# Tail of the last group: final expert output per tile, combine and second-norm statistics pipelined, output stored in two halves

A Trainium2 kernel in raw Bass, reviewed for correctness before it was run.

## The reference

~~~python
import numpy as np
import jax
import jax.numpy as jnp
def _softmax(x, axis=-1):
    return jax.nn.softmax(x, axis=axis)
def _gelu(x):
    return jax.nn.gelu(x, approximate=True)
def _silu(x):
    return jax.nn.silu(x)
def _sigmoid(x):
    return jax.nn.sigmoid(x)
def _layernorm(x, axis=-1, eps=1e-05):
    m = jnp.mean(x, axis=axis, keepdims=True)
    v = jnp.var(x, axis=axis, keepdims=True)
    return (x - m) / jnp.sqrt(v + eps)
def _scatter_add(tgt, idx, src, axis=0):
    return tgt.at[idx].add(src)
def _segment_sum(src, seg, n):
    return jax.ops.segment_sum(src, seg, n)
kernel_name = 'mk_pixart_resid_d1_seqx_r8_bc4d80'
def setup_inputs(seed: int=0):
    np.random.seed(seed)
    _w = jnp.asarray
    def _rec_inputs():
        import jax
        import jax.numpy as jnp
        _rk = jax.random.key(seed)
        x = 7.22e-05 + 1 * jax.random.normal(jax.random.fold_in(_rk, 1), (16, 128, 128), jnp.float32)
        _lenS = 128 - jax.random.randint(jax.random.fold_in(_rk, 7), (16,), 0, max(1, 128 // 4) + 1, jnp.int32)
        _lenS2 = 128 - jax.random.randint(jax.random.fold_in(_rk, 8), (16,), 0, max(1, 128 // 4) + 1, jnp.int32)
        _ctx_1024P = jax.random.normal(jax.random.fold_in(_rk, 11), (16, 16, 128), jnp.float32)
        _ctx_1024c = jax.random.dirichlet(jax.random.fold_in(_rk, 511), 0.3 * jnp.ones((16,), jnp.float32), (16, 128))
        _ctx_1024t = jnp.einsum('bsk,bkd->bsd', _ctx_1024c, _ctx_1024P)
        _ctx_1024t = _ctx_1024t * jax.lax.rsqrt(jnp.mean(jnp.square(_ctx_1024t)) + 1e-12) * 0.953939
        ctx_1024 = 5.54337e-07 + 0.0180436 * (_ctx_1024t + 0.3 * jax.random.normal(jax.random.fold_in(_rk, 611), (16, 128, 128), jnp.float32))
        cond_1024 = 0.000192168 + 0.0182672 * jax.random.normal(jax.random.fold_in(_rk, 12), (16, 128), jnp.float32)
        return (x, ctx_1024, cond_1024)
    x, ctx_1024, cond_1024 = _rec_inputs()
    def _L0_xcond_setup():
        import jax, jax.numpy as jnp
        import numpy as np
        B, S, H, L = (4, 256, 128, 4)
        CLAMP_LO, CLAMP_HI = (1e-08, 1.0 - 1e-08)
        LN_EPS = 1e-05
        def _linear_scan(a, b):
            def combine(left, right):
                al, bl = left
                ar, br = right
                return (ar * al, ar * bl + br)
            _, h = jax.lax.associative_scan(combine, (a, b), axis=1)
            return h
        def _mingru(x, Wz, bz, Wh, bh):
            z = jax.nn.sigmoid(jnp.einsum('bsi,hi->bsh', x, Wz) + bz)
            h_tilde = jnp.tanh(jnp.einsum('bsi,hi->bsh', x, Wh) + bh)
            a = jnp.clip(1.0 - z, CLAMP_LO, CLAMP_HI)
            return _linear_scan(a, z * h_tilde)
        def _layernorm(x, gamma, beta):
            mu = jnp.mean(x, axis=-1, keepdims=True)
            var = jnp.mean(jnp.square(x - mu), axis=-1, keepdims=True)
            return (x - mu) * jax.lax.rsqrt(var + LN_EPS) * gamma + beta
        def _stack(x, Wz, bz, Wh, bh, gamma, beta):
            h = x
            for i in range(L):
                h_new = _mingru(h, Wz[i], bz[i], Wh[i], bh[i])
                if i > 0:
                    h_new = h_new + h
                h = _layernorm(h_new, gamma, beta)
            return h
        key = jax.random.key(seed)
        ks = jax.random.split(key, 13)
        s = 1.0 / np.sqrt(H)
        u = lambda k, shape: jax.random.uniform(k, shape, jnp.float32, -s, s)
        return {'x': jax.random.normal(ks[0], (B, S, H), jnp.float32), 'fwd_Wz': u(ks[1], (L, H, H)), 'fwd_bz': u(ks[2], (L, H)), 'fwd_Wh': u(ks[3], (L, H, H)), 'fwd_bh': u(ks[4], (L, H)), 'bwd_Wz': u(ks[5], (L, H, H)), 'bwd_bz': u(ks[6], (L, H)), 'bwd_Wh': u(ks[7], (L, H, H)), 'bwd_bh': u(ks[8], (L, H)), 'fusion_W': u(ks[9], (H, 2 * H)), 'fusion_b': u(ks[10], (H,)), 'ln_gamma': jnp.ones((H,), jnp.float32), 'ln_beta': jnp.zeros((H,), jnp.float32)}
    _L0_xcond_all = _L0_xcond_setup()
    _L0_xcond_in = {k: v for k, v in _L0_xcond_all.items() if k in ('fusion_W', 'fusion_b', 'ln_gamma', 'ln_beta')}
    del _L0_xcond_all
    def _L0_ffn_setup():
        import jax, jax.numpy as jnp
        import numpy as np
        D_MODEL = 128
        N_HEAD = 16
        HEAD_DIM = D_MODEL // N_HEAD
        D_FF = 512
        N_EXPERTS = 4
        EPS = 1e-05
        def _layer_norm(x, gamma, beta):
            mu = jnp.mean(x, axis=-1, keepdims=True)
            var = jnp.mean((x - mu) ** 2, axis=-1, keepdims=True)
            return (x - mu) / jnp.sqrt(var + EPS) * gamma + beta
        key = jax.random.key(seed)
        ks = jax.random.split(key, 20)
        f32 = jnp.float32
        sc = 1.0 / np.sqrt(D_MODEL)
        scf = 1.0 / np.sqrt(D_FF)
        return {'src': jax.random.normal(ks[0], (4, 64, D_MODEL), f32), 'Wq': jax.random.normal(ks[1], (D_MODEL, D_MODEL), f32) * sc, 'bq': jnp.zeros((D_MODEL,), f32), 'Wk': jax.random.normal(ks[2], (D_MODEL, D_MODEL), f32) * sc, 'bk': jnp.zeros((D_MODEL,), f32), 'Wv': jax.random.normal(ks[3], (D_MODEL, D_MODEL), f32) * sc, 'bv': jnp.zeros((D_MODEL,), f32), 'Wo': jax.random.normal(ks[4], (D_MODEL, D_MODEL), f32) * sc, 'bo': jnp.zeros((D_MODEL,), f32), 'router_w': jax.random.normal(ks[5], (D_MODEL, 1), f32) * 0.05, 'router_b': jnp.zeros((1,), f32), 'W1': jax.random.normal(ks[6], (N_EXPERTS, D_MODEL, D_FF), f32) * sc, 'b1': jnp.zeros((N_EXPERTS, D_FF), f32), 'W2': jax.random.normal(ks[7], (N_EXPERTS, D_FF, D_MODEL), f32) * scf, 'b2': jnp.zeros((N_EXPERTS, D_MODEL), f32), 'ln1_g': jnp.ones((D_MODEL,), f32), 'ln1_b': jnp.zeros((D_MODEL,), f32), 'ln2_g': jnp.ones((D_MODEL,), f32), 'ln2_b': jnp.zeros((D_MODEL,), f32)}
    _L0_ffn_all = _L0_ffn_setup()
    _L0_ffn_in = {k: v for k, v in _L0_ffn_all.items() if k in ('Wq', 'bq', 'Wk', 'bk', 'Wv', 'bv', 'Wo', 'bo', 'router_w', 'router_b', 'W1', 'b1', 'W2', 'b2', 'ln1_g', 'ln1_b', 'ln2_g', 'ln2_b')}
    del _L0_ffn_all
    return {'x': x, 'ctx_1024': ctx_1024, 'cond_1024': cond_1024, 'L0_xcond_fusion_W': _L0_xcond_in['fusion_W'], 'L0_xcond_fusion_b': _L0_xcond_in['fusion_b'], 'L0_xcond_ln_gamma': _L0_xcond_in['ln_gamma'], 'L0_xcond_ln_beta': _L0_xcond_in['ln_beta'], 'L0_ffn_Wq': _L0_ffn_in['Wq'], 'L0_ffn_bq': _L0_ffn_in['bq'], 'L0_ffn_Wk': _L0_ffn_in['Wk'], 'L0_ffn_bk': _L0_ffn_in['bk'], 'L0_ffn_Wv': _L0_ffn_in['Wv'], 'L0_ffn_bv': _L0_ffn_in['bv'], 'L0_ffn_Wo': _L0_ffn_in['Wo'], 'L0_ffn_bo': _L0_ffn_in['bo'], 'L0_ffn_router_w': _L0_ffn_in['router_w'], 'L0_ffn_router_b': _L0_ffn_in['router_b'], 'L0_ffn_W1': _L0_ffn_in['W1'], 'L0_ffn_b1': _L0_ffn_in['b1'], 'L0_ffn_W2': _L0_ffn_in['W2'], 'L0_ffn_b2': _L0_ffn_in['b2'], 'L0_ffn_ln1_g': _L0_ffn_in['ln1_g'], 'L0_ffn_ln1_b': _L0_ffn_in['ln1_b'], 'L0_ffn_ln2_g': _L0_ffn_in['ln2_g'], 'L0_ffn_ln2_b': _L0_ffn_in['ln2_b']}
def reference(x, ctx_1024, cond_1024, L0_xcond_fusion_W, L0_xcond_fusion_b, L0_xcond_ln_gamma, L0_xcond_ln_beta, L0_ffn_Wq, L0_ffn_bq, L0_ffn_Wk, L0_ffn_bk, L0_ffn_Wv, L0_ffn_bv, L0_ffn_Wo, L0_ffn_bo, L0_ffn_router_w, L0_ffn_router_b, L0_ffn_W1, L0_ffn_b1, L0_ffn_W2, L0_ffn_b2, L0_ffn_ln1_g, L0_ffn_ln1_b, L0_ffn_ln2_g, L0_ffn_ln2_b):
    import jax
    import jax.numpy as jnp
    def _L0_xcond_ref(x, fwd_Wz, fwd_bz, fwd_Wh, fwd_bh, bwd_Wz, bwd_bz, bwd_Wh, bwd_bh, fusion_W, fusion_b, ln_gamma, ln_beta):
        import jax, jax.numpy as jnp
        import numpy as np
        B, S, H, L = (4, 256, 128, 4)
        CLAMP_LO, CLAMP_HI = (1e-08, 1.0 - 1e-08)
        LN_EPS = 1e-05
        def _linear_scan(a, b):
            def combine(left, right):
                al, bl = left
                ar, br = right
                return (ar * al, ar * bl + br)
            _, h = jax.lax.associative_scan(combine, (a, b), axis=1)
            return h
        def _mingru(x, Wz, bz, Wh, bh):
            z = jax.nn.sigmoid(jnp.einsum('bsi,hi->bsh', x, Wz) + bz)
            h_tilde = jnp.tanh(jnp.einsum('bsi,hi->bsh', x, Wh) + bh)
            a = jnp.clip(1.0 - z, CLAMP_LO, CLAMP_HI)
            return _linear_scan(a, z * h_tilde)
        def _layernorm(x, gamma, beta):
            mu = jnp.mean(x, axis=-1, keepdims=True)
            var = jnp.mean(jnp.square(x - mu), axis=-1, keepdims=True)
            return (x - mu) * jax.lax.rsqrt(var + LN_EPS) * gamma + beta
        def _stack(x, Wz, bz, Wh, bh, gamma, beta):
            h = x
            for i in range(L):
                h_new = _mingru(h, Wz[i], bz[i], Wh[i], bh[i])
                if i > 0:
                    h_new = h_new + h
                h = _layernorm(h_new, gamma, beta)
            return h
        h_fwd = _stack(x, fwd_Wz, fwd_bz, fwd_Wh, fwd_bh, ln_gamma, ln_beta)
        h_bwd = _stack(jnp.flip(x, axis=1), bwd_Wz, bwd_bz, bwd_Wh, bwd_bh, ln_gamma, ln_beta)
        h_bwd = jnp.flip(h_bwd, axis=1)
        h_comb = jnp.concatenate([h_fwd, h_bwd], axis=-1)
        return jnp.einsum('bsi,hi->bsh', h_comb, fusion_W) + fusion_b
    def _L0_ffn_ref(src, Wq, bq, Wk, bk, Wv, bv, Wo, bo, router_w, router_b, W1, b1, W2, b2, ln1_g, ln1_b, ln2_g, ln2_b):
        import jax, jax.numpy as jnp
        import numpy as np
        D_MODEL = 128
        N_HEAD = 16
        HEAD_DIM = D_MODEL // N_HEAD
        D_FF = 512
        N_EXPERTS = 4
        EPS = 1e-05
        def _layer_norm(x, gamma, beta):
            mu = jnp.mean(x, axis=-1, keepdims=True)
            var = jnp.mean((x - mu) ** 2, axis=-1, keepdims=True)
            return (x - mu) / jnp.sqrt(var + EPS) * gamma + beta
        B, T, _ = src.shape
        q = (src @ Wq + bq).reshape(B, T, N_HEAD, HEAD_DIM)
        k = (src @ Wk + bk).reshape(B, T, N_HEAD, HEAD_DIM)
        v = (src @ Wv + bv).reshape(B, T, N_HEAD, HEAD_DIM)
        scale = HEAD_DIM ** (-0.5)
        scores = jnp.einsum('bqhd,bkhd->bhqk', q, k) * scale
        probs = jax.nn.softmax(scores, axis=-1)
        attn = jnp.einsum('bhqk,bkhd->bqhd', probs, v).reshape(B, T, D_MODEL)
        attn = attn @ Wo + bo
        x = _layer_norm(src + attn, ln1_g, ln1_b)
        keys = (x @ router_w + router_b)[..., 0]
        expert_idx = jnp.remainder(jnp.floor(keys).astype(jnp.int32), N_EXPERTS)
        ff_out = jnp.zeros_like(x)
        for e in range(N_EXPERTS):
            h = jax.nn.relu(x @ W1[e] + b1[e])
            y = h @ W2[e] + b2[e]
            ff_out = ff_out + jnp.where((expert_idx == e)[..., None], y, 0.0)
        return _layer_norm(x + ff_out, ln2_g, ln2_b)
    x = x + _L0_xcond_ref(_layernorm(x, axis=-1), ctx_1024, cond_1024, ctx_1024, cond_1024, ctx_1024, cond_1024, ctx_1024, cond_1024, L0_xcond_fusion_W, L0_xcond_fusion_b, L0_xcond_ln_gamma, L0_xcond_ln_beta)
    x = x + _L0_ffn_ref(_layernorm(x, axis=-1), L0_ffn_Wq, L0_ffn_bq, L0_ffn_Wk, L0_ffn_bk, L0_ffn_Wv, L0_ffn_bv, L0_ffn_Wo, L0_ffn_bo, L0_ffn_router_w, L0_ffn_router_b, L0_ffn_W1, L0_ffn_b1, L0_ffn_W2, L0_ffn_b2, L0_ffn_ln1_g, L0_ffn_ln1_b, L0_ffn_ln2_g, L0_ffn_ln2_b)
    return x
_drawn_inputs = setup_inputs
def setup_inputs(seed=0):
    import zlib
    import numpy as np
    out = dict(_drawn_inputs(seed))
    spreads = {'L0_xcond_ln_gamma': (1.0, 0.2),
     'L0_xcond_ln_beta': (0.0, 0.1),
     'L0_ffn_bq': (0.0, 0.1),
     'L0_ffn_bk': (0.0, 0.8),
     'L0_ffn_bv': (0.0, 0.1),
     'L0_ffn_bo': (0.0, 0.1),
     'L0_ffn_b1': (0.0, 0.331),
     'L0_ffn_b2': (0.0, 0.1),
     'L0_ffn_ln1_g': (1.0, 0.2),
     'L0_ffn_ln1_b': (0.0, 0.1),
     'L0_ffn_ln2_g': (1.0, 0.2),
     'L0_ffn_ln2_b': (0.0, 0.1)}
    factors = {}
    for name, (base, spread) in spreads.items():
        noise = np.random.default_rng([zlib.crc32(name.encode()), seed]).standard_normal(out[name].shape)
        drawn = base * np.exp(spread * noise) if base else spread * noise
        out[name] = jnp.asarray(drawn.astype(out[name].dtype))
    for name, factor in factors.items():
        out[name] = (out[name] * factor).astype(out[name].dtype)
    return out
~~~

## The kernel before

This version passed the check below.

Parts that the change does not touch are left out, as marked.

~~~python
from contextlib import ExitStack
import concourse.bass as bass
from concourse import mybir
F32 = mybir.dt.float32
BF16 = mybir.dt.bfloat16
F32R = mybir.dt.float32r
I32 = mybir.dt.int32
U32 = mybir.dt.uint32
ALU = mybir.AluOpType
ACT = mybir.ActivationFunctionType
AX = mybir.AxisListType
P = 128
CHUNK = 512
TPC = CHUNK // P
LAYERS = 4
NHEAD = 16
HD = P // NHEAD
NE = 4
DFF = 512
FC = DFF // P
EPS = 1e-5
CLAMP_LO, CLAMP_HI = 1e-8, 1.0 - 1e-8
RSQRT_MAGIC = float(0x5F1FFF77)
RSQRT_STEPS = ((0.7038757896311395, 1.6818510386049268), (0.50000015752812, 1.5000004725843))
VPITCH = 2048 + 128
R_COND, R_GAMMA, R_BETA, R_FB, R_BQ, R_BK, R_G1, R_B1LN, R_B1 = 0, 4, 5, 6, 7, 8, 9, 10, 11
NVEC = R_B1 + NE * FC
STEPS = 8
QUADS_ACT, QUADS_DVE = ((0, 2), (0, 2, 3)), ((1, 3), (1,))
PAIRS = STEPS // 2
def build(nc, x, ctx_w, cond, fusion_w, fusion_b, ln_gamma, ln_beta, wq, bq, wk, bk, wv, bv, wo, bo,
          router_w, router_b, w1, b1, w2, b2, ln1_g, ln1_b, ln2_g, ln2_b, out):
    B, S, D = x.shape
    NT = B
    NG = NT // TPC
    assert (S, D) == (P, P) and NT % TPC == 0
    SCALE = float(HD) ** -0.5
    with ExitStack() as stack:
        def sb(name, shape, dt=F32):
            return stack.enter_context(nc.sbuf_tensor(name, shape, dt))
        def sem(name):
            return stack.enter_context(nc.semaphore(name))
        bank = [stack.enter_context(nc.psum_tensor(f"bank{i}", [P, 512], F32)) for i in range(8)]
# ... lines 44 to 68 left out
        with nc.sbuf_tensor("work", [P, NHEAD, CHUNK], F32) as work:
# ... lines 70 to 96 left out
            return diag[j // 2][:, 4 * (j % 2):4 * (j % 2) + 4, :]
        w1_in = probs[:, 0, :, :].rearrange("p (e a) q -> p e (a q)", e=NE)
        sums = sb("sums", [P, P])
        att = sb("att", [P, CHUNK])
        r1 = gate_wT[:, :, 0:P]
        xh = sb("xh", [P, TPC, P])
        xh2 = xh
        xaT = xnT
        xa_hi, xa_lo = (sb(n, [P, CHUNK], F32R) for n in ("xa_hi", "xa_lo"))
        key = sb("key", [P, TPC])
        kf = sb("kf", [P, 4, TPC])
        ki = sb("ki", [P, TPC], I32)
        mask = sb("mask", [P, TPC, NE])
        maskT = fw_rows[0:TPC * NE, 0, :]
        hid = z_and_t
        ym = a_buf[0]
        acc, x1b = a_buf[1][:, 0], a_buf[1][:, 1]
        o_s = ctx_rows
        names = """x_in0 x_in1 x_in2 x_in3 ctx_in vec_in fw_in rw_in attw_in bc_in b2_in w1_in w1_split w2_in out_done
        ident_done ones_done pool_init mask_done x_norm x_rowsT x_cols prep_T prep_cols
        w_cur u_ready gated decay s_ready rows_ready coef n_dve n_act cols_ready h_ready dve1
        fus_p fus_s fusT_p x1_r xn_r xnT_p xnT_s q_p q_hi_r q_lo_r k_p k_hi_r k_lo_r v_p v_r
        ks_p ks_act ks_dve qs_p qm_act qm_dve xnb_r
        sc_p mx_r mneg_r diag_r st_p exp_r pv_p sums_r att_r wo_p r1_r xh1_r xh1T_p xaT_s xa_hi_r xa_lo_r key_p mask_r
        maskT_p maskT_s b2_p hid_p relu_r y_p ym_r acc0_r acc_r xh2_r fin_pool o_r dve2""".split()
        s = {n: sem(n) for n in names}
        x_in = [s[f"x_in{i}"] for i in range(NG)]
        def col(r):
            return vec[:, r:r + 1]
        def tiles(ap):
            return ap.rearrange("p (t c) -> p t c", c=P)
        def chunk_of(k):
            c = (k % STEPS) // 2
            return slice(c * CHUNK, (c + 1) * CHUNK)
        class Chain:
            def __init__(self, eng, sm, base=0):
                self.eng, self.sm, self.base, self.n = eng, sm, base, 0
            def mark(self, ins):
                ins.then_inc(self.sm, 1)
                self.n += 1
            def then(self, ins):
                self.mark(ins)
                self.eng.wait_ge(self.sm, self.base + self.n)
        def wait(eng, name, value):
            if not isinstance(value, int) or value > 0:
                eng.wait_ge(s[name], value)
        def token_stats(dve, ch, src, slot, first=0, between=None):
            for i in range(TPC):
                last = dve.bn_stats(st[:, slot, first + i, :], src(i))
                if i == TPC - 1:
                    ch.mark(last)
                if between:
                    between()
        class Coefficients:
            LINKS = 12
            def __init__(self, dve, ch, slot, n, at=0):
                self.dve, self.ch, self.i = dve, ch, at
                self.before = ch.n
                self.mean_var = [st[:, slot, 0:n, j] for j in (1, 2, 4, 5)]
                self.tmp = [tmp[:, slot // 2, j, 0:n] for j in range(6)]
                self.rstd, self.nmr = co[:, slot, 0, 0:n], co[:, slot, 1, 0:n]
            def next(self, links=1):
                for _ in range(links):
                    ins = self.link(self.i)
                    self.i += 1
                    if self.i == self.LINKS:
                        return ins
                    self.ch.mark(ins)
                    self.before = self.ch.n
            def finish(self):
                return self.next(self.LINKS - self.i)
            def link(self, i):
                dve = self.dve
                even_m, even_v, odd_m, odd_v = self.mean_var
                msum, mdif, m2, v, y, w = self.tmp
                dve.wait_ge(self.ch.sm, self.ch.base + self.before)
                if i == 0:
                    dve.tensor_tensor(msum, even_m, odd_m, ALU.add)
# ... lines 175 to 188 left out
                if i < 11:
# ... lines 190 to 196 left out
                    return dve.scalar_tensor_tensor(out=self.rstd if step else y, in0=w, scalar=one_and_half,
                                                    in1=y, op0=ALU.add, op1=ALU.mult)
                return dve.scalar_tensor_tensor(out=self.nmr, in0=msum, scalar=-0.5, in1=self.rstd,
                                                op0=ALU.mult, op1=ALU.mult)
        def normalise(dve, dst, src, slot, first=0, between=None):
            for i in range(TPC):
                last = dve.tensor_scalar(dst(i), src(i), co[:, slot, 0, first + i:first + i + 1],
                                         co[:, slot, 1, first + i:first + i + 1], ALU.mult, ALU.add)
                if between and i < TPC - 1:
                    between()
            return last
        def u_bank(k, layer0):
            return bank[(k // 2) % 2 if layer0 else k % 2]
        def rows_bank(k):
            return bank[2 + k % 4]
# ... lines 212 to 215 left out
        def _(sp):
            xr = x.rearrange("b s d -> s b d")
            r = 0
            for v in (cond[0:LAYERS, :], ln_gamma, ln_beta, fusion_b, bq, bk, ln1_g, ln1_b,
                      b1.rearrange("e (c d) -> (e c) d", d=P)):
                v2 = v if len(v.shape) == 2 else v.rearrange("(o d) -> o d", o=1)
                if r == 0:
                    sp.dma_start(x_rows[:, 0:TPC, :], xr[:, 0:TPC, :]).then_inc(x_in[0], 16)
                    sp.dma_start(ctx_rows[:, :, :], ctx_w[0:LAYERS].rearrange("l h i -> h l i")).then_inc(s["ctx_in"], 16)
                sp.dma_start(vec_rows[r:r + v2.shape[0], :], v2).then_inc(s["vec_in"], 16)
                r += v2.shape[0]
            for c in range(1, NG):
                sp.dma_start(x_rows[:, TPC * c:TPC * (c + 1), :], xr[:, TPC * c:TPC * (c + 1), :]).then_inc(x_in[c], 16)
            sp.dma_start(fw_rows[:, :, :], fusion_w.rearrange("h (a i) -> h a i", a=2)).then_inc(s["fw_in"], 16)
            for t, w in ((wq_s, wq), (wk_s, wk), (wv_s, wv), (wo_s, wo)):
                sp.dma_start(t[:, :], w).then_inc(s["attw_in"], 16)
            for t, v in ((bv_bc, bv), (bo_bc, bo), (g2_bc, ln2_g), (b2ln_bc, ln2_b), (rb_bc, router_b)):
                sp.dma_start(t[:, :], v.rearrange("(o d) -> o d", o=1).to_broadcast([P, v.shape[0]])).then_inc(s["bc_in"], 16)
            sp.dma_start(rw_s[:, :], router_w).then_inc(s["rw_in"], 16)
            sp.wait_ge(s["pool_init"], 1)
            for t in range(TPC):
                sp.dma_start(b2_blk[NE * t:NE * t + NE, t, :], b2).then_inc(s["b2_in"], 16)
            sp.dma_start(w1_in, w1.rearrange("e d f -> d e f")).then_inc(s["w1_in"], 16)
            for e in range(NE):
                sp.dma_start(w2_s[:, e, :, :], w2[e].rearrange("(c f) d -> f c d", f=P)).then_inc(s["w2_in"], 16)
            out_v = out.rearrange("b s d -> s b d")
            with sp.Fori(0, NG) as g:
                sp.wait_ge(s["o_r"], g + 1)
                sp.dma_start(out_v[:, bass.ds(g * TPC, TPC), :], o_s[:, :, :]).then_inc(s["out_done"], 16)
            sp.wait_ge(s["out_done"], 16 * NG)
        @block.gpsimd
        def _(pool):
            pool.memset(ident[:, :], 0.0).then_inc(s["ident_done"], 1)
            pool.memset(ident_bf[:, :], 0.0).then_inc(s["ident_done"], 1)
            pool.wait_ge(s["ident_done"], 2)
            for m in (ident[:, :], ident_bf[:, :]):
                pool.affine_select(out=m, in_=m, compare_op=ALU.not_equal, fill=1.0, base=0,
                                   pattern=[[-1, P]], channel_multiplier=1).then_inc(s["ident_done"], 1)
            pool.memset(ones_bf[:, :], 1.0).then_inc(s["ones_done"], 1)
            pool.memset(b2_blk[:, :, :], 0.0).then_inc(s["pool_init"], 1)
            for d in range(2):
                pool.memset(h[d][:, :], 0.0).then_inc(s["pool_init"], 1)
            pool.memset(a_buf[0][:, :, :, 0:1], 0.0).then_inc(s["pool_init"], 1)
            pool.memset(a_buf[1][:, :, :, P - 1:P], 0.0).then_inc(s["pool_init"], 1)
            pool.memset(v_z[:, 0, :], 0.0).then_inc(s["pool_init"], 1)
            def decay(l, k, dirs=1):
                n, i = l * STEPS + k, k % 4
                wait(pool, "gated", n + dirs)
                wait(pool, "s_ready", n - 2)
                pool.tensor_tensor(b_buf[:, i, :], z_buf[:, i, :], t_buf[:, i, :],
                                   ALU.mult).then_inc(s["decay"], dirs)
                for d in ((k % 2,) if dirs == 1 else (0, 1)):
                    keep = slice(1, P) if d == 0 else slice(0, P - 1)
                    pool.tensor_scalar(a_buf[d][:, (k // 2) % 2, :, keep], tiles(z_buf[:, i, :])[:, :, keep],
                                       -1.0, 1.0, ALU.mult, ALU.add).then_inc(s["decay"], 1)
            for k in range(0, STEPS, 2):
                decay(0, k, dirs=2)
            with pool.Fori(1, LAYERS) as l:
                for k in range(STEPS):
                    decay(l, k)
# ... lines 276 to 282 left out
            for e in range(NE):
                pool.tensor_scalar(w1_hi[:, e, :], w1_in[:, e, :], 1.0, 1.0, ALU.mult, ALU.mult).then_inc(s["w1_split"], 1)
            for e in range(NE):
                pool.wait_ge(s["w1_split"], NE + e)
# ... lines 287 to 289 left out
            def residual(g):
                pool.wait_ge(s["xn_r"], g + 1)
                wait(pool, "r1_r", g)
                pool.tensor_tensor(xnb[:, :, :], xn[:, :, :], bo_bc[:, :].unsqueeze(1).to_broadcast([P, TPC, P]),
                                   ALU.add).then_inc(s["xnb_r"], 1)
            def add_expert(g, e):
                pool.wait_ge(s["ym_r"], NE * g + e + 1)
                if e == 1:
                    pool.wait_ge(s["acc0_r"], g + 1)
                else:
                    pool.wait_ge(s["acc_r"], (NE - 1) * g + e - 1)
                pool.tensor_tensor(acc[:, :, :], acc[:, :, :], ym[:, e % 2, :, :],
                                   ALU.add).then_inc(s["acc_r"], 1)
            def finish(g, last=False):
                pool.wait_ge(s["x1_r"], g + 1)
                pool.tensor_tensor(x1b[:, :, :], x_rows[:, bass.ds(g * TPC, TPC), :],
                                   b2ln_bc[:, :].unsqueeze(1).to_broadcast([P, TPC, P]),
                                   ALU.add).then_inc(s["fin_pool"], 1)
                if last:
                    return
                pool.wait_ge(s["xh2_r"], g + 1)
                wait(pool, "out_done", 16 * g)
                pool.tensor_tensor(o_s[:, :, :], xh2[:, :, :], g2_bc[:, :].unsqueeze(1).to_broadcast([P, TPC, P]),
                                   ALU.mult).then_inc(s["fin_pool"], 1)
                pool.wait_ge(s["fin_pool"], 2 * g + 2)
                pool.tensor_tensor(o_s[:, :, :], o_s[:, :, :], x1b[:, :, :], ALU.add).then_inc(s["o_r"], 1)
            def spread_shift(g, t):
                for j in range(4):
                    pool.wait_ge(s["mneg_r"], NHEAD * g + 4 * t + j + 1)
                    wait(pool, "st_p", NHEAD * g + 4 * t + j - 3)
                    pool.tensor_tensor(diag_of(j), ident_bf[:, :].unsqueeze(1).to_broadcast([P, 4, P]),
                                       mneg[:, t % 2, 4 * j:4 * j + 4].unsqueeze(2).to_broadcast([P, 4, P]),
                                       ALU.mult).then_inc(s["diag_r"], 1)
            def group(g, moe=True, more=True):
                spread_shift(g, 1)
# ... lines 325 to 345 left out
        def _(pe):
# ... lines 347 to 374 left out
            def to_rows(l, k):
# ... lines 376 to 378 left out
                wait(pe, "s_ready", n + 1)
                wait(pe, "n_dve" if k % 2 == 0 else "n_act", m - 1)
                src = h[k % 2][:, chunk_of(k)]
                for t in range(TPC):
# ... lines 383 to 388 left out
            def to_cols(l, k):
                n, m = l * STEPS + k, l * (STEPS // 2) + k // 2
                wait(pe, "n_dve" if k % 2 == 0 else "n_act", m + 1)
                wait(pe, "h_ready", n - 1)
                for t in range(TPC):
# ... lines 394 to 437 left out
            def queries_keys(g, q_bank=bank[6], k_bank=bank[7], relus=0):
                pe.wait_ge(s["xnT_s"], g + 1)
                pe.wait_ge(s["x1_r"], g + 1)
                wait(pe, "relu_r", relus - 1)
                pe.matmul(k_bank[:, :], wk_s[:, :], xnT[:, :], start=True, stop=True).then_inc(s["k_p"], 1)
                wait(pe, "relu_r", relus)
                pe.matmul(q_bank[:, :], wq_s[:, :], xnT[:, :], start=True, stop=True).then_inc(s["q_p"], 1)
            def stack_keys(g):
# ... lines 446 to 498 left out
            def weighted_values(g, t, moe):
                pe.wait_ge(s["exp_r"], NHEAD * g + 4 * t + 4)
                if t == 0:
                    pe.wait_ge(s["v_r"], g + 1)
                    if moe:
                        pe.wait_ge(s["acc0_r"], g)
                else:
                    pe.wait_ge(s["att_r"], TPC * g + t)
# ... lines 507 to 518 left out
            def back_to_cols(g, moe):
                pe.wait_ge(s["xh1_r"], g + 1)
                if moe:
                    pe.wait_ge(s["relu_r"], NE * FC * g)
                for t in range(TPC):
                    last = turn(bank[6][:, t * P:(t + 1) * P], xh[:, t, :])
                last.then_inc(s["xh1T_p"], 1)
            def router(g, more):
# ... lines 527 to 530 left out
                if more:
                    score_for_max(g + 1, 0, 0)
                wait(pe, "ym_r", NE * g)
                for t in range(TPC):
                    last = pe.matmul(bank[5][:, t:t + 1], xaT[:, t * P:(t + 1) * P], rw_s[:, :],
                                     start=True, stop=True)
                last.then_inc(s["key_p"], 1)
            def turn_mask(g):
                pe.wait_ge(s["mask_r"], g + 1)
                turn(bank[5][0:TPC * NE, 0:P], mask[:, :, :].rearrange("p t e -> p (t e)")).then_inc(s["maskT_p"], 1)
            def routed_bias(g):
                pe.wait_ge(s["maskT_s"], g + 1)
                pe.matmul(bank[4][:, :], maskT[:, :], b2_blk[:, :, :],
                          start=False, stop=True, skip_group_check=True).then_inc(s["b2_p"], 1)
            def hidden(g, e, behind=(), flip=0, pieces=range(FC)):
                for c in pieces:
                    if c < 2 and behind:
                        name, value = behind[c]
                        pe.wait_ge(s[name], value)
                    wait(pe, "relu_r", NE * FC * g + FC * e + c - 1)
                    at, dst = slice(c * P, (c + 1) * P), bank[6 + (c + flip) % 2]
                    pe.matmul(dst[:, :], w1_hi[:, e, at], xa_hi[:, :], start=True, stop=False)
                    pe.matmul(dst[:, :], w1_lo[:, e, at], xa_hi[:, :], start=False, stop=False)
                    if e == 0 and c == 0:
                        pe.wait_ge(s["xa_lo_r"], g + 1)
                    pe.matmul(dst[:, :], w1_hi[:, e, at], xa_lo[:, :], start=False, stop=True).then_inc(s["hid_p"], 1)
            def expert_out(g, e, t, dst=bank[5]):
                if t == 0:
                    pe.wait_ge(s["relu_r"], NE * FC * g + FC * (e + 1))
                    if dst is not bank[5]:
                        pe.wait_ge(s["mx_r"], NHEAD * NG)
                    elif e:
                        pe.wait_ge(s["ym_r"], NE * g + e)
                for c in range(FC):
                    last = pe.matmul(dst[:, t * P:(t + 1) * P], hid[:, e % 2, c, t * P:(t + 1) * P],
                                     w2_s[:, e, c, :], start=(c == 0), stop=(c == FC - 1))
                if t == TPC - 1:
                    last.then_inc(s["y_p"], 1)
            def expert(g, e, dst=bank[5]):
                for t in range(TPC):
                    expert_out(g, e, t, dst)
            def group(g, moe=True, more=True):
                m = g - 1
                if more:
                    fusion(g + 1)
                shifted_scores(g, 0, between=(lambda c: hidden(
                    m, 1, (("v_r", g + 1), ("fus_s", g + 2)) if more else (), flip=more, pieces=(c,))) if moe else None)
                shifted_scores(g, 1)
                weighted_values(g, 0, moe)
                if more:
                    if moe:
                        pe.wait_ge(s["relu_r"], NE * FC * m + 2 * FC)
                    turn_fusion(g + 1)
                if moe:
                    expert(m, 1)
                shifted_scores(g, 2)
                weighted_values(g, 1, moe)
                if more:
                    turn_xn(g + 1)
                shifted_scores(g, 3, between=(lambda c: hidden(
                    m, 2, (("x1_r", g + 2), ("xnT_s", g + 2)) if more else (), flip=more, pieces=(c,))) if moe else None)
                if more:
                    queries_keys(g + 1, relus=NE * FC * m + 3 * FC if moe else 0)
                weighted_values(g, 2, moe)
                if more:
                    stack_keys(g + 1)
                else:
                    hidden(m, 3)
                weighted_values(g, 3, moe)
# ... lines 600 to 603 left out
                if not more:
                    expert_out(m, 2, 0)
                    expert_out(m, 2, 1)
                project(g)
                if more and moe:
                    hidden(m, 3, pieces=range(2, FC))
                if not more:
                    expert_out(m, 2, 2)
                    expert_out(m, 2, 3)
                    expert(m, 3, bank[0])
                elif moe:
                    expert(m, 2)
                    pe.wait_ge(s["relu_r"], NE * FC * g)
                if more:
                    values(g + 1)
# ... lines 619 to 630 left out
                if not more:
                    hidden(g, 1)
                expert_out(g, 0, 0)
                if more:
                    score_for_max(g + 1, 0, 2)
                expert_out(g, 0, 1)
                if more:
                    score_for_max(g + 1, 0, 3)
                expert_out(g, 0, 2)
                expert_out(g, 0, 3)
            to_rows(LAYERS - 1, STEPS - 3)
            pe.wait_ge(s["h_ready"], (LAYERS - 1) * STEPS + 2)
# ... lines 643 to 649 left out
            to_cols(LAYERS - 1, STEPS - 4)
            to_cols(LAYERS - 1, STEPS - 3)
            turn_xn(0, bank[0])
            pe.wait_ge(s["attw_in"], 64)
            queries_keys(0, bank[0], bank[1])
            window(LAYERS - 1, PAIRS + 2, gates=False)
            pe.wait_ge(s["ones_done"], 1)
            pe.wait_ge(s["mask_done"], 3)
            stack_keys(0)
            stack_queries(0)
            for j in range(4):
                score_for_max(0, 0, j)
            pe.wait_ge(s["h_ready"], LAYERS * STEPS)
            values(0)
            for name, v in (("w1_split", 2 * NE), ("w2_in", 64), ("b2_in", 64), ("rw_in", 16), ("pool_init", 5 + 3 * TPC)):
                pe.wait_ge(s[name], v)
            group(0, moe=False)
            with pe.Fori(1, NG - 1) as g:
                group(g)
            group(NG - 1, more=False)
            hidden(NG - 1, 2)
            expert(NG - 1, 1)
            hidden(NG - 1, 3)
            expert(NG - 1, 2)
            expert(NG - 1, 3, bank[0])
        @block.scalar
        def _(act):
            act.wait_ge(s["ident_done"], 4)
            act.activation(key[:, :], ident[:, 0:TPC], ACT.Sigmoid)
            act.wait_ge(s["prep_T"], 1)
            act.activation(gate_wT[:, :, 0:P], tiles(bank[0][:, :]), ACT.Identity).then_inc(s["prep_cols"], 1)
            act.wait_ge(s["prep_T"], 2)
            act.activation(vec[:, :], bank[1][:, 0:NVEC], ACT.Identity)
            act.activation(gate_wT[:, :, P], bank[1][:, R_COND:R_COND + LAYERS], ACT.Identity).then_inc(s["prep_cols"], 1)
            act.wait_ge(s["prep_cols"], 2)
            def x_cols(c):
                act.wait_ge(s["x_rowsT"], c + 1)
                act.activation(xT[:, c * CHUNK:(c + 1) * CHUNK], rows_bank(c)[:, :], ACT.Identity).then_inc(s["x_cols"], 1)
            def gates(l, k, layer0=False):
                n, i = l * STEPS + k, k % 4
                dirs = 2 if layer0 else 1
                wait(act, "u_ready", n + dirs)
                wait(act, "decay", 2 * (n - 2))
                src = u_bank(k, layer0)[:, :]
                bias = gate_wT[:, 0, P:P + 1] if layer0 else gate_cur[:, P:P + 1]
                act.activation(z_buf[:, i, :], src, ACT.Sigmoid, bias=bias)
                act.activation(t_buf[:, i, :], src, ACT.Tanh, bias=bias).then_inc(s["gated"], dirs)
            def norm(l, k):
                n, m = l * STEPS + k, l * (STEPS // 2) + k // 2
# ... lines 699 to 777 left out
            def relu(g, e, flip=0, pieces=range(FC)):
                for c in pieces:
                    act.wait_ge(s["hid_p"], NE * FC * g + FC * e + c + 1)
                    act.activation(hid[:, e % 2, c, :], bank[6 + (c + flip) % 2][:, :], ACT.Relu,
                                   bias=col(R_B1 + FC * e + c)).then_inc(s["relu_r"], 1)
            def mask_rows(g):
                act.wait_ge(s["maskT_p"], g + 1)
                act.activation(maskT[:, :], bank[5][0:TPC * NE, 0:P], ACT.Identity).then_inc(s["maskT_s"], 1)
            def group(g, moe=True, more=True):
                m = g - 1
# ... lines 788 to 840 left out
        def _(dve):
# ... lines 842 to 868 left out
            def clip(ch, l, k, layer0=False):
                n, d = l * STEPS + k, k % 2
                a = a_buf[d][:, (k // 2) % 2, :, slice(1, P) if d == 0 else slice(0, P - 1)]
                wait(dve, "decay", 2 * (n + (2 if layer0 and d == 0 else 1)))
                ch.mark(dve.tensor_scalar(a, a, CLAMP_LO, CLAMP_HI, ALU.max, ALU.min))
                return ch.n
            def scan(ch, l, k, clipped, layer0=False):
                n, d, i = l * STEPS + k, k % 2, ((k - k % 2) if layer0 else k) % 4
                dve.wait_ge(ch.sm, ch.base + clipped)
                wait(dve, "rows_ready", n - 3)
                a = a_buf[d][:, (k // 2) % 2, :, :].rearrange("p t c -> p (t c)")
                b, out_s = b_buf[:, i, :], s_buf[:, k % 4, :]
                if d:
                    a, b, out_s = a[:, ::-1], b[:, ::-1], out_s[:, ::-1]
                dve.tensor_tensor_scan(out_s, a, b, 0.0, ALU.mult, ALU.add).then_inc(s["s_ready"], 1)
            def stats(ch, l, k, between):
                wait(dve, "rows_ready", l * STEPS + k + 1)
# ... lines 886 to 894 left out
            SPLIT = 7
            def window(ch, l, j, first=0, last=PAIRS, scans=True, layer0=False, side=None,
# ... lines 897 to 901 left out
                def old_link():
                    if old and old.i < old.LINKS:
                        final = old.next()
                        if final:
                            final.then_inc(s["coef"], 1)
                def new_link():
                    if new and new.i < SPLIT:
# ... lines 909 to 937 left out
            PER_LAYER = 2 * STEPS + PAIRS * (Coefficients.LINKS - 1)
# ... lines 939 to 944 left out
            class Norm:
                LINKS = Coefficients.LINKS
# ... lines 947 to 950 left out
                def link(self, n=1):
                    if self.co.i + n < self.co.LINKS:
                        self.co.next(n)
                def finish(self, ch, dst, name):
                    ch.then(self.co.finish())
                    normalise(dve, dst, self.src, 2).then_inc(s[name], 1)
            def front_rows(ch, g, fused=bank[7]):
                dve.wait_ge(s["fusT_p"], g + 1)
# ... lines 959 to 970 left out
            def low_parts(g, q_bank=bank[6], k_bank=bank[7]):
                for lo, hi, src, bias, ready, done in ((k_lo, k_hi, k_bank, R_BK, "k_hi_r", "k_lo_r"),
                                                       (q_lo, q_hi, q_bank, R_BQ, "q_hi_r", "q_lo_r")):
                    dve.wait_ge(s[ready], g + 1)
                    dve.scalar_tensor_tensor(out=lo[:, :], in0=src[:, :], scalar=col(bias), in1=hi[:, :].bitcast(F32),
                                             op0=ALU.add, op1=ALU.subtract).then_inc(s[done], 1)
            def key_stacks(g):
                for j in (1, 3):
# ... lines 979 to 995 left out
            def maxima(g, t, between=no_link):
                def negate(j):
                    at = slice(4 * j, 4 * j + 4)
                    dve.wait_ge(s["mx_r"], NHEAD * g + 4 * t + j + 1)
                    dve.tensor_scalar(mneg[:, t % 2, at], mx[:, t % 2, at], -1.0, None, ALU.mult).then_inc(s["mneg_r"], 1)
                for j in range(4):
                    dve.wait_ge(s["sc_p"], NHEAD * g + 4 * t + j + 1)
# ... lines 1003 to 1010 left out
            def attended(ch, g, t, between=no_link):
# ... lines 1012 to 1015 left out
                between()
                dve.wait_ge(ch.sm, ch.base + ch.n)
                at = slice(t * P, (t + 1) * P)
                dve.tensor_tensor(att[0:64, at], bank[4][0:64, 0:P], sums[64:128, :], ALU.mult)
                dve.tensor_tensor(att[64:128, at], bank[4][64:128, P:2 * P], sums[0:64, :],
                                  ALU.mult).then_inc(s["att_r"], 1)
            def first_norm(ch, g):
                dve.wait_ge(s["wo_p"], g + 1)
                dve.wait_ge(s["xnb_r"], g + 1)
                dve.tensor_tensor(r1[:, :, :], tiles(bank[4][:, :]), xnb[:, :, :], ALU.add).then_inc(s["r1_r"], 1)
                dve.wait_ge(s["r1_r"], g + 1)
                return Norm(ch, lambda i: r1[:, i, :])
# ... lines 1028 to 1035 left out
            def route(ch, g):
# ... lines 1037 to 1042 left out
                ch.then(dve.scalar_tensor_tensor(out=fl, in0=fq, scalar=-float(NE), in1=fl, op0=ALU.mult, op1=ALU.add))
                wait(dve, "maskT_p", g)
                for e in range(NE):
                    last = dve.tensor_scalar(mask[:, :, e], fl, float(e), None, ALU.is_equal)
                last.then_inc(s["mask_r"], 1)
            def masked(g, e, src=bank[5]):
                dve.wait_ge(s["y_p"], NE * g + e + 1)
                if e == 3:
                    dve.wait_ge(s["acc_r"], 3 * g + 1)
                dve.tensor_tensor(ym[:, e % 2, :, :], tiles(src[:, :]),
                                  mask[:, :, e:e + 1].to_broadcast([P, TPC, P]), ALU.mult).then_inc(s["ym_r"], 1)
            def first_expert(g):
                masked(g, 0)
                dve.wait_ge(s["b2_p"], g + 1)
                dve.wait_ge(s["ym_r"], NE * g + 1)
                dve.tensor_tensor(acc[:, :, :], ym[:, 0, :, :], tiles(bank[4][:, :]), ALU.add).then_inc(s["acc0_r"], 1)
            def second_norm(ch, g):
                dve.wait_ge(s["acc_r"], 3 * g + 3)
                return Norm(ch, lambda i: acc[:, i, :])
            def finish_second(ch, g, norm):
                wait(dve, "o_r", g)
                dve.wait_ge(s["xh1T_p"], min(g + 2, NG) if isinstance(g, int) else g + 2)
                norm.finish(ch, lambda i: xh2[:, i, :], "xh2_r")
            def group(ch, g, moe=True, more=True):
# ... lines 1067 to 1091 left out
                if not more:
                    norm.link(1)
                    masked(m, 2)
                wait(dve, "xh1T_p", g)
                norm.finish(ch, lambda i: xh[:, i, :], "xh1_r")
                if moe and more:
                    masked(m, 2)
                if more:
                    value_rows(g + 1)
                if moe:
                    masked(m, 3, bank[5] if more else bank[0])
                xa_low(g)
                route(ch, g)
                norm = second_norm(ch, m) if moe else None
                if more:
                    maxima(g + 1, 0, between=norm.link if moe else no_link)
                if moe:
                    finish_second(ch, m, norm)
            ch = Chain(dve, s["dve2"])
            low_parts(0, bank[0], bank[1])
            key_stacks(0)
            dve.wait_ge(s["s_ready"], LAYERS * STEPS)
            dve.wait_ge(s["cols_ready"], LAYERS * STEPS)
            query_heads(0)
            maxima(0, 0)
            dve.wait_ge(s["pool_init"], 5 + 3 * TPC)
            dve.wait_ge(s["bc_in"], 16 * 5)
            value_rows(0)
            group(ch, 0, moe=False)
            before, PER_GROUP = ch.n, 3 * (Norm.LINKS + 1) + 1 + TPC + 11
            with dve.Fori(1, NG - 1) as g:
                ch = Chain(dve, s["dve2"], (g - 1) * PER_GROUP + before)
                group(ch, g)
                assert ch.n == PER_GROUP, ch.n
            ch = Chain(dve, s["dve2"], before + (NG - 2) * PER_GROUP)
            group(ch, NG - 1, more=False)
            first_expert(NG - 1)
            masked(NG - 1, 1)
            masked(NG - 1, 2)
            masked(NG - 1, 3, bank[0])
            dve.wait_ge(s["ym_r"], NE * NG)
            dve.wait_ge(s["acc_r"], 3 * NG - 1)
            dve.tensor_tensor(acc[:, :, :], acc[:, :, :], ym[:, (NE - 1) % 2, :, :], ALU.add).then_inc(s["acc_r"], 1)
            finish_second(ch, NG - 1, second_norm(ch, NG - 1))
            dve.wait_ge(s["xh2_r"], NG)
            dve.wait_ge(s["out_done"], 16 * (NG - 1))
            ch.then(dve.tensor_tensor(o_s[:, :, :], xh2[:, :, :], g2_bc[:, :].unsqueeze(1).to_broadcast([P, TPC, P]),
                                      ALU.mult))
            dve.wait_ge(s["fin_pool"], 2 * NG - 1)
            dve.tensor_tensor(o_s[:, :, :], o_s[:, :, :], x1b[:, :, :], ALU.add).then_inc(s["o_r"], 1)
_P = "L0_ffn_"
_INS = ["x", "ctx_1024", "cond_1024", "L0_xcond_fusion_W", "L0_xcond_fusion_b", "L0_xcond_ln_gamma",
        "L0_xcond_ln_beta"] + [_P + n for n in (
            "Wq", "bq", "Wk", "bk", "Wv", "bv", "Wo", "bo", "router_w", "router_b", "W1", "b1", "W2", "b2",
            "ln1_g", "ln1_b", "ln2_g", "ln2_b")]
def kernel(**inputs):
    import numpy as _np
    import concourse.bacc as _bacc
    from concourse import mybir as _mybir
    from concourse.bass_utils import run_bass_kernel_spmd as _run
    nc = _bacc.Bacc("TRN2", target_bir_lowering=False, num_devices=1)
    arrays, args = {}, []
    for name in _INS:
        a = _np.ascontiguousarray(inputs[name])
        arrays[f"in_{name}_dram"] = a
        args.append(nc.dram_tensor(f"in_{name}_dram", a.shape, _mybir.dt.from_np(a.dtype), kind="ExternalInput").ap())
    shape = _np.shape(inputs["x"])
    args.append(nc.dram_tensor("out_dram", shape, _mybir.dt.float32, kind="ExternalOutput").ap())
    build(nc, *args)
    r = _run(nc, [arrays], core_ids=[0])
    return r.results[0]["out_dram"]
~~~

## The change

The change shortens the serial tail after the last expert of the last group. PE writes each token tile of that output to its own PSUM bank and signals it with `y_tile`. DVE can then mask a tile, add it to `acc` and take its `bn_stats` in a three-stage software pipeline while PE computes the next tile. The scale by gamma, the residual add and the store are split into two halves, so the first DMA leaves while DVE finishes the second half.

~~~diff
--- before.py
+++ after.py
@@ -117,9 +117,9 @@
         w_cur u_ready gated decay s_ready rows_ready coef n_dve n_act cols_ready h_ready dve1
         fus_p fus_s fusT_p x1_r xn_r xnT_p xnT_s q_p q_hi_r q_lo_r k_p k_hi_r k_lo_r v_p v_r
         ks_p ks_act ks_dve qs_p qm_act qm_dve xnb_r
         sc_p mx_r mneg_r diag_r st_p exp_r pv_p sums_r att_r wo_p r1_r xh1_r xh1T_p xaT_s xa_hi_r xa_lo_r key_p mask_r
-        maskT_p maskT_s b2_p hid_p relu_r y_p ym_r acc0_r acc_r xh2_r fin_pool o_r dve2""".split()
+        maskT_p maskT_s b2_p hid_p relu_r y_p y_tile ym_r acc0_r acc_r xh2_r fin_pool o_r dve2""".split()
         s = {n: sem(n) for n in names}
         x_in = [s[f"x_in{i}"] for i in range(NG)]
         def col(r):
             return vec[:, r:r + 1]
@@ -238,12 +238,16 @@
             sp.dma_start(w1_in, w1.rearrange("e d f -> d e f")).then_inc(s["w1_in"], 16)
             for e in range(NE):
                 sp.dma_start(w2_s[:, e, :, :], w2[e].rearrange("(c f) d -> f c d", f=P)).then_inc(s["w2_in"], 16)
             out_v = out.rearrange("b s d -> s b d")
-            with sp.Fori(0, NG) as g:
+            with sp.Fori(0, NG - 1) as g:
                 sp.wait_ge(s["o_r"], g + 1)
                 sp.dma_start(out_v[:, bass.ds(g * TPC, TPC), :], o_s[:, :, :]).then_inc(s["out_done"], 16)
-            sp.wait_ge(s["out_done"], 16 * NG)
+            for i in range(2):
+                sp.wait_ge(s["o_r"], NG + i)
+                at = (NG - 1) * TPC + 2 * i
+                sp.dma_start(out_v[:, at:at + 2, :], o_s[:, 2 * i:2 * i + 2, :]).then_inc(s["out_done"], 16)
+            sp.wait_ge(s["out_done"], 16 * (NG + 1))
         @block.gpsimd
         def _(pool):
             pool.memset(ident[:, :], 0.0).then_inc(s["ident_done"], 1)
             pool.memset(ident_bf[:, :], 0.0).then_inc(s["ident_done"], 1)
@@ -553,9 +557,9 @@
                     pe.matmul(dst[:, :], w1_lo[:, e, at], xa_hi[:, :], start=False, stop=False)
                     if e == 0 and c == 0:
                         pe.wait_ge(s["xa_lo_r"], g + 1)
                     pe.matmul(dst[:, :], w1_hi[:, e, at], xa_lo[:, :], start=False, stop=True).then_inc(s["hid_p"], 1)
-            def expert_out(g, e, t, dst=bank[5]):
+            def expert_out(g, e, t, dst=bank[5], final=False):
                 if t == 0:
                     pe.wait_ge(s["relu_r"], NE * FC * g + FC * (e + 1))
                     if dst is not bank[5]:
                         pe.wait_ge(s["mx_r"], NHEAD * NG)
@@ -563,9 +567,11 @@
                         pe.wait_ge(s["ym_r"], NE * g + e)
                 for c in range(FC):
                     last = pe.matmul(dst[:, t * P:(t + 1) * P], hid[:, e % 2, c, t * P:(t + 1) * P],
                                      w2_s[:, e, c, :], start=(c == 0), stop=(c == FC - 1))
-                if t == TPC - 1:
+                if final:
+                    last.then_inc(s["y_tile"], 1)
+                elif t == TPC - 1:
                     last.then_inc(s["y_p"], 1)
             def expert(g, e, dst=bank[5]):
                 for t in range(TPC):
                     expert_out(g, e, t, dst)
@@ -670,9 +676,10 @@
             hidden(NG - 1, 2)
             expert(NG - 1, 1)
             hidden(NG - 1, 3)
             expert(NG - 1, 2)
-            expert(NG - 1, 3, bank[0])
+            for t in range(TPC):
+                expert_out(NG - 1, 3, t, bank[t], final=True)
         @block.scalar
         def _(act):
             act.wait_ge(s["ident_done"], 4)
             act.activation(key[:, :], ident[:, 0:TPC], ACT.Sigmoid)
@@ -1127,19 +1134,35 @@
             group(ch, NG - 1, more=False)
             first_expert(NG - 1)
             masked(NG - 1, 1)
             masked(NG - 1, 2)
-            masked(NG - 1, 3, bank[0])
-            dve.wait_ge(s["ym_r"], NE * NG)
             dve.wait_ge(s["acc_r"], 3 * NG - 1)
-            dve.tensor_tensor(acc[:, :, :], acc[:, :, :], ym[:, (NE - 1) % 2, :, :], ALU.add).then_inc(s["acc_r"], 1)
-            finish_second(ch, NG - 1, second_norm(ch, NG - 1))
+            marks = []
+            for i in range(TPC + 2):
+                if i < TPC:
+                    dve.wait_ge(s["y_tile"], i + 1)
+                    ch.mark(dve.tensor_tensor(ym[:, 1, i, :], bank[i][:, i * P:(i + 1) * P],
+                                              mask[:, i, NE - 1:NE].to_broadcast([P, P]), ALU.mult))
+                    marks.append(ch.n)
+                if 1 <= i <= TPC:
+                    dve.wait_ge(ch.sm, ch.base + marks[i - 1])
+                    ch.mark(dve.tensor_tensor(acc[:, i - 1, :], acc[:, i - 1, :], ym[:, 1, i - 1, :], ALU.add))
+                    summed = ch.n
+                if i >= 2:
+                    dve.wait_ge(ch.sm, ch.base + (summed if i > TPC else summed - 2))
+                    last = dve.bn_stats(st[:, 2, i - 2, :], acc[:, i - 2, :])
+            ch.mark(last)
+            ch.then(Coefficients(dve, ch, 2, TPC).finish())
+            dve.wait_ge(s["out_done"], 16 * (NG - 1))
+            dve.wait_ge(s["fin_pool"], 2 * NG - 1)
+            normalise(dve, lambda i: xh2[:, i, :], lambda i: acc[:, i, :], 2).then_inc(s["xh2_r"], 1)
             dve.wait_ge(s["xh2_r"], NG)
-            dve.wait_ge(s["out_done"], 16 * (NG - 1))
-            ch.then(dve.tensor_tensor(o_s[:, :, :], xh2[:, :, :], g2_bc[:, :].unsqueeze(1).to_broadcast([P, TPC, P]),
-                                      ALU.mult))
-            dve.wait_ge(s["fin_pool"], 2 * NG - 1)
-            dve.tensor_tensor(o_s[:, :, :], o_s[:, :, :], x1b[:, :, :], ALU.add).then_inc(s["o_r"], 1)
+            gamma = g2_bc[:, :].unsqueeze(1).to_broadcast([P, 2, P])
+            for i in (0, 2):
+                ch.mark(dve.tensor_tensor(o_s[:, i:i + 2, :], xh2[:, i:i + 2, :], gamma, ALU.mult))
+            for i in (0, 2):
+                dve.wait_ge(ch.sm, ch.base + ch.n - (i == 0))
+                dve.tensor_tensor(o_s[:, i:i + 2, :], o_s[:, i:i + 2, :], x1b[:, i:i + 2, :], ALU.add).then_inc(s["o_r"], 1)
 _P = "L0_ffn_"
 _INS = ["x", "ctx_1024", "cond_1024", "L0_xcond_fusion_W", "L0_xcond_fusion_b", "L0_xcond_ln_gamma",
         "L0_xcond_ln_beta"] + [_P + n for n in (
             "Wq", "bq", "Wk", "bk", "Wv", "bv", "Wo", "bo", "router_w", "router_b", "W1", "b1", "W2", "b2",
~~~

## The check

The check is the build for the chip, then a run in the instruction-level simulator with its race detector on. The run must end, and the outputs must be finite and agree with the reference within bounds. The ways it can end:

A. it passes
B. a data race: two accesses to the same memory (SBUF, PSUM or DRAM) that nothing orders, a PSUM bank conflict among them
C. a semaphore race: a wait that different increments can meet, or an increment or clear that is not ordered with a wait and can change what the wait sees
D. deadlock or hang: instructions wait on each other for ever, whether the build finds the cycle, the simulator stops, or the run times out
E. NaN or inf turns up in an output or on the way
F. wrong values: finite, but they differ from the reference by more than the check allows
G. a read of memory that was never written or still holds another tile's data, or an access out of bounds
H. the build refuses the kernel: no space, an operand or instruction that the hardware rules do not allow, or a check of the builder such as low-precision accumulation
I. the chip stops the program with an error

## The review, before the run

With x of shape (16, 128, 128), NT = 16, TPC = 4 and NG = 4.

**PSUM banks.** `expert_out(NG - 1, 3, t, bank[t], final=True)` now also writes banks 1 to 3.
- At t = 0 PE waits `mx_r` >= 64, so every maximum has been read.
- `weighted_values(3, 3)` already waited `exp_r` >= 64, so every exponential has been read too.
- DVE's read of bank 0 in `masked(m, 3, bank[0])` is covered, because `expert(NG - 1, 2)` waits `ym_r` >= 14 first.
- DVE reads `bank[i][:, i * P:(i + 1) * P]`, the columns PE wrote, after `y_tile` >= i + 1. PE is then in a different bank. Safe.

**Counts.**
- `y_p` ends at 15, and the last visible waiter is `masked(NG - 1, 2)` at 15.
- `ym_r` ends at 15, which Pool's e = 2 add needs.
- `acc_r` ends at 11, which DVE waits for. That covers the reuse of `ym[:, 1]` and the contents of `acc`.
- `o_r` gets three increments from Pool and two from DVE. SP waits 1 to 3, then 4 and 5.
- `out_done` ends at 48 + 32 = 80 = 16 * (NG + 1). DVE's wait at 48 precedes the `o_r` increment that releases the half stores, so they cannot meet it early.
- `fin_pool` ends at 7 = 2 * NG - 1.

**Waits dropped with `finish_second`.** `o_r` >= 3 follows from `out_done` >= 48. PE's read of `xh` precedes its `y_tile` increments in PE order. Overwriting `xh2` is safe.

**Final halves.** After two marks, the waits are `ch.n - 1` for the first half and `ch.n` for the second. Each add waits for its own multiply. Shapes, the `[P, 1]` broadcast of the mask and the column layout are right.

**The DVE pipeline on `dve2`.** This kernel guards its own DVE read-after-write pairs with a semaphore even when other instructions lie between, as `Coefficients.link` and `maxima` do. The Trainium skill's VectorE page likewise says that the drain between two DVE instructions does not make a same-engine read-after-write safe. So each wait value matters. Let n be `ch.n` before the loop.

| i | ym mark | acc mark | bn_stats tile | waits for | needs |
|---|---|---|---|---|---|
| 0 | n+1 | – | – | – | – |
| 1 | n+2 | tile 0: n+3 | – | – | – |
| 2 | n+4 | tile 1: n+5 | 0 | n+3 | n+3 |
| 3 | n+6 | tile 2: n+7 | 1 | n+5 | n+5 |
| 4 | none | tile 3: n+8 | 2 | n+6 | n+7 |
| 5 | none | – | 3 | n+8 | n+8 |

The expression is `summed if i > TPC else summed - 2`. The offset of 2 assumes that two marks are made per trip. At i = 4 = TPC the `if i < TPC` arm is skipped, so only the add of tile 3 is marked. `summed - 2` is then n+6, the mask multiply of tile 3, not the add of tile 2 at n+7.

Nothing else closes the gap. The add of tile 3 just before waits `marks[3]`, which is also n+6. So `dve.bn_stats(st[:, 2, 2, :], acc[:, 2, :])` reads `acc[:, 2, :]` with no completed wait on the instruction that writes it. `bn_stats` of tile 1 and the add of tile 3 lie between, so values may well come out right. A detector that orders accesses by semaphores has no edge here.

This line deserves the least trust. The only escape is a detector that accepts program order within DVE, and the care taken everywhere else argues against that.

**The rest.** `ch.mark(last)` after tile 3 covers all four `bn_stats` before the coefficients. `ch.then(...)` covers `co` before `normalise`, and `xh2_r` >= 4 covers `xh2`. The arithmetic is unchanged.

Chances: A 12, B 80, C 3, D 1, E 0.5, F 1.5, G 0.5, H 1, I 0.5.

Forecast: B

## The result

The version failed with a data race.

~~~text
RaceCondition: Single-core race (core 0)
READ(a_bwd) without proper synchronization with prior op WRITE(a_bwd) which is DVE instruction #1126, but this READ is only synchronized with DVE instructions through #1125.
Prior Instruction I-4635 : DVE TensorTensor wait:S[dve2]>=197 out=[dt.float32@a_bwd_set+256:[[1024, 128], [1, 128]]] in=[dt.float32@a_bwd_set+256:[[1024, 128], [1, 128]], dt.float32@a_fwd_set+768:[[1024, 128], [1, 128]]] op=AluOpType.add  update:S[dve2]++1
Current Instruction I-4641 : DVE BNStats wait:S[dve2]>=199 out=[dt.float32@st_set+108:[[144, 128], [1, 6]]] in=[dt.float32@a_bwd_set+256:[[1024, 128], [1, 128]]] 
~~~

## The repair

A later version passed the same check. Against the failing version:

~~~diff
--- before.py
+++ after.py
@@ -1130,31 +1130,31 @@
                 ch = Chain(dve, s["dve2"], (g - 1) * PER_GROUP + before)
                 group(ch, g)
                 assert ch.n == PER_GROUP, ch.n
             ch = Chain(dve, s["dve2"], before + (NG - 2) * PER_GROUP)
             group(ch, NG - 1, more=False)
             first_expert(NG - 1)
             masked(NG - 1, 1)
             masked(NG - 1, 2)
             dve.wait_ge(s["acc_r"], 3 * NG - 1)
-            marks = []
+            masks, sums_of = [], []
             for i in range(TPC + 2):
                 if i < TPC:
                     dve.wait_ge(s["y_tile"], i + 1)
                     ch.mark(dve.tensor_tensor(ym[:, 1, i, :], bank[i][:, i * P:(i + 1) * P],
                                               mask[:, i, NE - 1:NE].to_broadcast([P, P]), ALU.mult))
-                    marks.append(ch.n)
+                    masks.append(ch.n)
                 if 1 <= i <= TPC:
-                    dve.wait_ge(ch.sm, ch.base + marks[i - 1])
+                    dve.wait_ge(ch.sm, ch.base + masks[i - 1])
                     ch.mark(dve.tensor_tensor(acc[:, i - 1, :], acc[:, i - 1, :], ym[:, 1, i - 1, :], ALU.add))
-                    summed = ch.n
+                    sums_of.append(ch.n)
                 if i >= 2:
-                    dve.wait_ge(ch.sm, ch.base + (summed if i > TPC else summed - 2))
+                    dve.wait_ge(ch.sm, ch.base + sums_of[i - 2])
                     last = dve.bn_stats(st[:, 2, i - 2, :], acc[:, i - 2, :])
             ch.mark(last)
             ch.then(Coefficients(dve, ch, 2, TPC).finish())
             dve.wait_ge(s["out_done"], 16 * (NG - 1))
             dve.wait_ge(s["fin_pool"], 2 * NG - 1)
             normalise(dve, lambda i: xh2[:, i, :], lambda i: acc[:, i, :], 2).then_inc(s["xh2_r"], 1)
             dve.wait_ge(s["xh2_r"], NG)
             gamma = g2_bc[:, :].unsqueeze(1).to_broadcast([P, 2, P])
             for i in (0, 2):
~~~

## Why

The fault is one wait value in the new DVE tail: `dve.wait_ge(ch.sm, ch.base + (summed if i > TPC else summed - 2))`. It is meant to stop until the add that writes `acc[:, i - 2, :]` has completed, just before `dve.bn_stats(st[:, 2, i - 2, :], acc[:, i - 2, :])` reads that tile.

`summed` is the mark of the newest add, that of tile i - 1. The add of tile i - 2 lies two marks earlier only if the trip made two marks: one for the mask multiply and one for the add. Let n be the value of `dve2` just before the loop.

- Trip 2 marks the mask multiply n+4 and the add of tile 1 n+5. The wait is n+3, which is the add of tile 0.
- Trip 3 marks the mask multiply of tile 3 n+6 and the add of tile 2 n+7. The wait is n+5, the add of tile 1.
- Trip 4 skips `if i < TPC:`, so it makes one mark only, the add of tile 3, n+8. `summed - 2` gives n+6, the mask multiply of tile 3. The add of tile 2 is n+7.
- Trip 5 uses `summed` itself, n+8, which is right.

The message carries these numbers.

- **The writer** is a TensorTensor with `op=AluOpType.add` and output `a_bwd_set+256`. `acc` is `a_buf[1][:, 0]`, so 256 elements is tile 2. Its second input is `a_fwd_set+768`, and `ym` is `a_buf[0]`, so 512 + 256 is `ym[:, 1, 2, :]`.
- **Its wait**, `wait:S[dve2]>=197`, is `marks[2]`, or n+4. That makes n equal to 193 and the add's own mark 200.
- **The reader** is the BNStats with `wait:S[dve2]>=199`, which is n+6. Its output `st_set+108` fits `st[:, 2, 2, :]` if each slot holds 48 elements. A row of 144 divided into three such slots agrees with this, although the allocation of `st` is left out.

So the read waits for 199 where the writer posts 200. The tool states the same distance: the write is "DVE instruction #1126" and the read is ordered only "through #1125". In code order the mask multiply of tile 3 comes immediately before the add of tile 2. The add of tile 3 in trip 4 does not help, since it waits for `marks[3]`, also n+6.

In the repair, `sums_of.append(ch.n)` records the mark of every add. `dve.wait_ge(ch.sm, ch.base + sums_of[i - 2])` then waits for the mark of the exact tile being read. The four waits become n+3, n+5, n+7 and n+8, so only trip 4 changes.

This is a cure, not a silencing. The reader now waits for the increment that its writer makes on completion. Renaming `marks` to `masks` changes nothing in the program. All the rest of the change stayed as it was and passed with the repaired wait: `y_tile`, banks 1 to 3, the split store and the halved final adds.

Replacing `summed - 2` by `summed - (2 if i < TPC else 1)` would give the same four values (not run).

The evidence does not settle whether the failing version would have computed wrong numbers.

## On a chip

Possibly, but it is not shown: the Trainium skill's VectorE page says that the drain does not make a same-engine read-after-write safe, and reports stale reads between two consecutive DVE instructions. The same page reports that one intervening DVE operation removed the effect, and in the code `bn_stats` of tile 1 and the add of tile 3 lie between this write and this read. Correct values are therefore likely on a chip, without any semaphore that guarantees them.

## The review in hindsight

The review named the letter and the line. The deciding step was the table of marks per trip, with the row for i = 4 showing "none" under the ym mark, a wait for n+6 and a need for n+7. From it came the sentence "The offset of 2 assumes that two marks are made per trip."

It then tested whether another wait covered the gap and found that the add of tile 3 waits for the same n+6. The message agrees with these values: the waits printed are 197 for the write and 199 for the read, which are n+4 and n+6 with n = 193, and the write's mark, which is not printed, is then 200.

It was also right to treat program order within DVE as no order for the detector. It based this on the kernel's own habit of waiting on its DVE chain and on the skill page. The banks, counts and split store that it declared safe remained unchanged in the version that passed. No real flaw shows.

## What to carry to other kernels

When a software pipeline waits for "the last mark minus a constant", write out the marks trip by trip, including the fill and drain trips where a stage is skipped, because the constant is exact only where that many marks separate the producer's mark from the last one. Recording each producer's mark in a list and indexing it by tile removes the arithmetic, as the passing version shows. A later DVE instruction that reads data which DVE wrote still needs a wait or an explicit drain that covers its producer's completion: the race detector accepted neither program order nor two instructions in between.
